# A change to a kernel

A Trainium2 kernel in Tile. Each change is traced through the code before it is run; then its result is given, and at the end why.

## The inputs

The reference program's inputs, by name, type and shape:

~~~text
L0_attn_x: float32 [1, 2048, 512]
L0_attn_Wq: float32 [2048, 512]
L0_attn_Wk: float32 [512, 512]
L0_attn_Wv: float32 [512, 512]
L0_attn_Wo: float32 [512, 2048]
L0_ffn_w_cls: float32 [64, 512]
L0_ffn_bias: float32 [64]
L0_ffn_w_gate_up: float32 [32, 512, 512]
L0_ffn_w_down: float32 [32, 256, 512]
~~~

## The kernel

This version passes the check below.

~~~python
from contextlib import ExitStack
import concourse.bass as bass
import concourse.tile as tile
from concourse import mybir
from concourse.bass import ts
from concourse.masks import make_identity
from concourse._compat import with_exitstack
F32 = mybir.dt.float32
I32 = mybir.dt.int32
BF16 = mybir.dt.bfloat16
AF = mybir.ActivationFunctionType
ALU = mybir.AluOpType
AX = mybir.AxisListType
PSUM = bass.MemoryType.PSUM
DRAM = bass.MemoryType.DRAM
P = 128
S = 2048
D = 512
H = 16
G = 4
R = H // G
HD = 128
SB = 512
NSB = S // SB
NC = SB // P
KD = D // P
E = 32
EZ = 64
TOPK = 8
CAP = 256
Q = 4
NQ = E // Q
SL = P // Q
C2 = SL + P
NCOL = 2 * E
FI = 256
NU = 10
AHEAD_W = 5
SCALE = 1.5
BIG = 16384.0
NONE = 4096
LISTED = S // P - 2
NS = (SL + P) * NCOL
XW = D + E
XR = S + P
@with_exitstack
def linattn_moe(
    ctx: ExitStack,
    tc: tile.TileContext,
    x: bass.AP,
    wqT: bass.AP,
    wkT: bass.AP,
    wvT: bass.AP,
    woT: bass.AP,
    wcT: bass.AP,
    bias: bass.AP,
    wgu: bass.AP,
    wdn: bass.AP,
    cosT: bass.AP,
    sinT: bass.AP,
    out: bass.AP,
):
    nc = tc.nc
    dram = ctx.enter_context(tc.tile_pool(name="dram", bufs=1, space=DRAM))
    const = ctx.enter_context(tc.tile_pool(name="const", bufs=1))
    rows = dram.tile([XR, XW], F32, name="rows")
    slots = [dram.tile([NS, 1], I32, name=f"slots{k}") for k in range(TOPK)]
    ident = const.tile([P, P], F32, name="ident")
    make_identity(nc, ident)
    causal = const.tile([P, P], F32, name="causal")
    nc.gpsimd.memset(causal, 1.0)
    nc.gpsimd.affine_select(
        out=causal, in_=causal, compare_op=ALU.is_ge, fill=0.0, base=0,
        pattern=[[1, P]], channel_multiplier=-1,
    )
    before = const.tile([P, P], F32, name="before")
    nc.gpsimd.memset(before, 1.0)
    nc.gpsimd.affine_select(
        out=before, in_=before, compare_op=ALU.is_gt, fill=0.0, base=0,
        pattern=[[1, P]], channel_multiplier=-1,
    )
    ones = const.tile([P, P], F32, name="ones")
    nc.gpsimd.memset(ones, 1.0)
    mhalf = const.tile([P, NC], F32, name="mhalf")
    nc.gpsimd.memset(mhalf, -0.5)
    off_e = const.tile([P, E], F32, name="off_e")
    nc.gpsimd.iota(off_e, pattern=[[-1, E]], base=int(BIG), channel_multiplier=0,
                   allow_small_or_imprecise_dtypes=True)
    places = const.tile([P, SL], F32, name="places")
    nc.gpsimd.iota(places, pattern=[[1, SL]], base=0, channel_multiplier=0,
                   allow_small_or_imprecise_dtypes=True)
    tok2 = const.tile([P, S // P, 2], BF16, name="tok2")
    nc.gpsimd.iota(tok2[:, :, 0], pattern=[[0, S // P]], base=0, channel_multiplier=1,
                   allow_small_or_imprecise_dtypes=True)
    nc.gpsimd.iota(tok2[:, :, 1], pattern=[[1, S // P]], base=-NONE // P, channel_multiplier=0,
                   allow_small_or_imprecise_dtypes=True)
    held = const.tile([P, NQ, 2], F32, name="held")
    nc.gpsimd.memset(held, 0.0)
    nobody_f = const.tile([P, NQ], F32, name="nobody_f")
    nc.gpsimd.iota(nobody_f, pattern=[[0, NQ]], base=S, channel_multiplier=1,
                   allow_small_or_imprecise_dtypes=True)
    ranks = const.tile([P, E], F32, name="ranks")
    nc.gpsimd.iota(ranks, pattern=[[1, NQ], [NQ, Q]], base=0, channel_multiplier=0,
                   allow_small_or_imprecise_dtypes=True)
    rank_b = const.tile([P, NQ], F32, name="rank_b")
    for j in range(Q):
        nc.gpsimd.iota(rank_b[ts(j, SL)], pattern=[[1, NQ]], base=NQ * j, channel_multiplier=0,
                       allow_small_or_imprecise_dtypes=True)
    number = const.tile([P, 1], F32, name="number")
    nc.gpsimd.iota(number, pattern=[[0, 1]], base=0, channel_multiplier=1,
                   allow_small_or_imprecise_dtypes=True)
    own = const.tile([2 * E, E], F32, name="own")
    nc.gpsimd.tensor_tensor(own, ident[: 2 * E, :E], ident[: 2 * E, E : 2 * E], ALU.add)
    placed = const.tile([2 * E, 2 * E], F32, name="placed")
    nc.gpsimd.memset(placed, 0.0)
    rank = const.tile([P, E], F32, name="rank")
    eids = const.tile([P, E], I32, name="eids")
    bits = const.tile([P, E // 2], F32, name="bits")
    nc.gpsimd.memset(bits[:, 0:1], 1.0)
    for i in (1, 2, 4, 8):
        nc.gpsimd.tensor_scalar(bits[:, i : 2 * i], bits[:, :i], float(2 ** i), None, ALU.mult)
    mine = const.tile([P, Q], F32, name="mine")
    nc.gpsimd.memset(mine, 0.0)
    for j in range(Q):
        nc.gpsimd.memset(mine[ts(j, SL), j : j + 1], 1.0)
    tok = const.tile([P, S // P], I32, name="tok")
    nc.gpsimd.iota(tok, pattern=[[P, S // P]], base=0, channel_multiplier=1)
    selcum = const.tile([P, E], F32, name="selcum")
    nc.gpsimd.memset(selcum, 0.0)
    bias_r = const.tile([P, EZ], F32, name="bias_r")
    wc = const.tile([P, KD, EZ], F32, name="wc")
    idx = const.tile([P, 2 * E], I32, name="idx")
    idx_m_f = const.tile([P, NQ], F32, name="idx_m_f")
    ai_last = const.tile([P, TOPK], I32, name="ai_last")
    flags = const.tile([P, 4], I32, name="flags")
    slots_v = [t.rearrange("(p j) o -> p (j o)", j=NCOL) for t in slots]
    units = ctx.enter_context(tc.tile_pool(name="units", bufs=NU))
    weights = {}
    more_units = []
    def load_pair(i):
        home = units if i % 5 < 3 else more_units[0]
        tag = "unit" if home is units else "more"
        vs = [nc.values_load(eids[0:1, n : n + 1], engines=[mybir.EngineType.SP], min_val=0, max_val=E - 1,
                             skip_runtime_bounds_check_because="places hold a permutation of the experts")
              for n in (2 * i, 2 * i + 1)]
        for n, v in zip((2 * i, 2 * i + 1), vs):
            gu = home.tile([P, KD, 2, FI // P, P], F32, tag=tag, name=f"gu_{n}")
            nc.sync.dma_start(out=gu.rearrange("p k a c f -> p k (a c f)"),
                              in_=wgu[bass.ds(v, 1)].rearrange("e (k p) f -> p (e k) f", p=P))
            weights[n] = gu
        dn = home.tile([P, 2, FI // P, D], F32, tag=tag, name=f"dn_{i}")
        for j, v in enumerate(vs):
            nc.sync.dma_start(out=dn[:, j], in_=wdn[bass.ds(v, 1)].rearrange("e (k p) f -> p (e k) f", p=P))
            weights[2 * i + j] = weights[2 * i + j], dn[:, j]
    def list_further(ch, ai):
        for k in range(TOPK):
            nc.gpsimd.indirect_dma_start(
                out=slots[k][:, :],
                out_offset=bass.IndirectOffsetOnAxis(ap=ai[:, k : k + 1], axis=0),
                in_=tok[:, ch : ch + 1],
                in_offset=None,
                bounds_check=NS - 1,
                oob_is_err=False,
            )
    with ExitStack() as ph:
        wts = ph.enter_context(tc.tile_pool(name="wts", bufs=1))
        blk = ph.enter_context(tc.tile_pool(name="blk", bufs=2))
        xnp = ph.enter_context(tc.tile_pool(name="xnp", bufs=1))
        qkp = ph.enter_context(tc.tile_pool(name="qkp", bufs=2))
        vap = ph.enter_context(tc.tile_pool(name="vap", bufs=NC))
        otp = ph.enter_context(tc.tile_pool(name="otp", bufs=G))
        stp = ph.enter_context(tc.tile_pool(name="stp", bufs=2))
        tmp = ph.enter_context(tc.tile_pool(name="tmp", bufs=2))
        sml = ph.enter_context(tc.tile_pool(name="sml", bufs=2))
        p_tr = ph.enter_context(tc.tile_pool(name="p_tr", bufs=2, space=PSUM))
        p_pj = ph.enter_context(tc.tile_pool(name="p_pj", bufs=2, space=PSUM))
        p_sc = ph.enter_context(tc.tile_pool(name="p_sc", bufs=1, space=PSUM))
        p_o = ph.enter_context(tc.tile_pool(name="p_o", bufs=2, space=PSUM))
        p_ms = ph.enter_context(tc.tile_pool(name="p_ms", bufs=1, space=PSUM))
        def load_block(sb):
            xs = blk.tile([P, NC, D], F32, tag="xs", name=f"xs_{sb}")
            if sb == 0:
                for c in range(NC):
                    nc.sync.dma_start(out=xs[:, c, :], in_=x[ts(c, P), :])
                first_weights()
            else:
                nc.sync.dma_start(out=xs, in_=x[ts(sb, SB), :].rearrange("(c p) d -> p c d", p=P))
            cs = blk.tile([P, SB], F32, tag="cs", name=f"cs_{sb}")
            nc.sync.dma_start(out=cs, in_=cosT[:, ts(sb, SB)])
            sn = blk.tile([P, SB], F32, tag="sn", name=f"sn_{sb}")
            nc.sync.dma_start(out=sn, in_=sinT[:, ts(sb, SB)])
            return xs, cs, sn
        wk = units.tile([P, KD, G * HD], F32, tag="unit", name="wk")
        wv = units.tile([P, KD, G * HD], F32, tag="unit", name="wv")
        wq = [units.tile([P, KD, R * HD], F32, tag="unit", name=f"wq_{g}") for g in range(G)]
        wo = [units.tile([P, R, D], F32, tag="unit", name=f"wo_{g}") for g in range(G)]
        def first_weights():
            nc.sync.dma_start(out=wk, in_=wkT.rearrange("(k p) o -> p k o", p=P))
            nc.sync.dma_start(out=wq[0], in_=wqT[:, ts(0, R * HD)].rearrange("(k p) o -> p k o", p=P))
        blocks = {0: load_block(0)}
        nc.sync.dma_start(out=wv, in_=wvT.rearrange("(k p) o -> p k o", p=P))
        for g in range(1, G):
            nc.sync.dma_start(out=wq[g], in_=wqT[:, ts(g, R * HD)].rearrange("(k p) o -> p k o", p=P))
        for g in range(G):
            nc.sync.dma_start(out=wo[g], in_=woT[ts(g, R * HD), :].rearrange("(h p) o -> p h o", p=P))
        nc.sync.dma_start(out=wc, in_=wcT.rearrange("(k p) o -> p k o", p=P))
        nc.sync.dma_start(out=bias_r, in_=bias.to_broadcast([P, EZ]))
        def rstd_of(var, n, name):
            v = sml.tile([P, n], F32, tag=f"lnv{n}", name=f"lnv_{name}")
            nc.vector.tensor_scalar(v, var, 1e-5, None, ALU.add)
            r = sml.tile([P, n], F32, tag=f"lnr{n}", name=f"lnr_{name}")
            rstd_of.last = nc.gpsimd.tensor_tensor(r, v, mhalf[:, :n], ALU.pow)
            return r
        def norm_block(sb):
            xs, _, _ = blocks[sb]
            mv = sml.tile([P, NC, 2], F32, tag="mv4", name=f"mv_{sb}")
            for c in range(NC):
                st = sml.tile([P, 6], F32, tag="st", name=f"st_{sb}_{c}")
                nc.vector.bn_stats(st, xs[:, c, :])
                nc.vector.bn_aggr(mv[:, c, :], st)
            rstd = rstd_of(mv[:, :, 1], NC, f"{sb}")
            xT = xnp.tile([P, KD, SB], F32, tag="xT", name=f"xT_{sb}")
            for c in range(NC):
                xn = tmp.tile([P, D], F32, tag="row", name=f"xn_{sb}_{c}")
                nc.vector.tensor_scalar(
                    xn, xs[:, c, :], mv[:, c, 0:1], rstd[:, c : c + 1], ALU.subtract, ALU.mult
                )
                pt = p_tr.tile([P, KD, P], F32, tag="tr", name=f"pxt_{sb}_{c}")
                for k in range(KD):
                    nc.tensor.transpose(pt[:, k, :], xn[:, ts(k, P)], ident)
                nc.scalar.copy(xT[:, :, ts(c, P)], pt)
            return xT
        def values(sb, c, xT):
            pv = p_pj.tile([P, G, HD], F32, tag="pj", name=f"pv_{sb}_{c}")
            pvf = pv.rearrange("p g d -> p (g d)")
            for k in range(KD):
                nc.tensor.matmul(pvf, lhsT=xT[:, k, ts(c, P)], rhs=wv[:, k, :],
                                 start=(k == 0), stop=(k == KD - 1))
            va = vap.tile([P, G, HD + 1], F32, tag="va", name=f"va_{sb}_{c}")
            nc.gpsimd.memset(va[:, :, HD : HD + 1], 1.0)
            nc.scalar.copy(va[:, :, :HD], pv)
            return va
        def rope_feature(dst, ps, sb, name):
            _, cs, sn = blocks[sb]
            b = tmp.tile([P, SB], F32, tag="rb", name=f"rb_{name}")
            hh = HD // 2
            nc.vector.tensor_tensor(dst, ps, cs, ALU.mult)
            nc.vector.tensor_tensor(b[:hh], ps[hh:], sn[hh:], ALU.mult)
            nc.vector.tensor_tensor(b[hh:], ps[:hh], sn[:hh], ALU.mult)
            nc.vector.tensor_tensor(dst, dst, b, ALU.add)
            nc.vector.tensor_scalar(b, dst, 0.0, None, ALU.min)
            nc.scalar.activation(b, b, AF.Exp)
            nc.vector.scalar_tensor_tensor(dst, dst, 0.0, b, ALU.max, ALU.add)
        def project(sb, g, xT):
            kT = qkp.tile([P, SB], F32, tag="kT", name=f"kT_{sb}_{g}")
            pk = p_pj.tile([P, SB], F32, tag="pj", name=f"pk_{sb}_{g}")
            for k in range(KD):
                nc.tensor.matmul(pk, lhsT=wk[:, k, ts(g, HD)], rhs=xT[:, k, :],
                                 start=(k == 0), stop=(k == KD - 1))
            rope_feature(kT, pk, sb, f"k{sb}_{g}")
            qT = qkp.tile([P, R, SB], F32, tag="qT", name=f"qT_{sb}_{g}")
            for r in range(R):
                pq = p_pj.tile([P, SB], F32, tag="pj", name=f"pq_{sb}_{g}_{r}")
                for k in range(KD):
                    nc.tensor.matmul(pq, lhsT=wq[g][:, k, ts(r, HD)], rhs=xT[:, k, :],
                                     start=(k == 0), stop=(k == KD - 1))
                rope_feature(qT[:, r, :], pq, sb, f"q{sb}_{g}_{r}")
            return kT, qT
        state = [None] * G
        def attend(sb, g, c, proj, va, oT):
            kT, qT = proj
            n = f"{sb}_{g}_{c}"
            cc = ts(c, P)
            psc = p_sc.tile([P, R, P], F32, tag="sc", name=f"psc_{n}")
            nc.tensor.matmul(psc, lhsT=kT[:, cc], rhs=qT[:, :, cc], start=True, stop=True)
            at = tmp.tile([P, R, P], F32, tag="at", name=f"at_{n}")
            nc.vector.tensor_tensor(at, psc, causal.unsqueeze(1).to_broadcast([P, R, P]), ALU.mult)
            old = state[g]
            osb = tmp.tile([P, R, HD], F32, tag="osb", name=f"osb_{n}")
            for j in range(R // 2):
                po = p_o.tile([P, 2, HD + 1], F32, tag="o", name=f"po_{n}_{j}")
                for i in range(2):
                    r = 2 * j + i
                    nc.tensor.matmul(po[:, i, :], lhsT=at[:, r, :], rhs=va[:, g, :],
                                     start=True, stop=(old is None))
                    if old is not None:
                        nc.tensor.matmul(po[:, i, :], lhsT=qT[:, r, cc], rhs=old,
                                         start=False, stop=True)
                den = sml.tile([P, 2], F32, tag="den", name=f"den_{n}_{j}")
                nc.vector.tensor_scalar(den, po[:, :, HD], 1e-6, None, ALU.add)
                nc.vector.reciprocal(den, den)
                for i in range(2):
                    nc.scalar.mul(osb[:, 2 * j + i, :], po[:, i, :HD], den[:, i : i + 1])
            if sb < NSB - 1 or c < NC - 1:
                pk = p_tr.tile([P, HD], F32, tag="tr", name=f"pk_{n}")
                nc.tensor.transpose(pk, kT[:, cc], ident)
                kk = tmp.tile([P, HD], F32, tag="kk", name=f"kk_{n}")
                nc.scalar.copy(kk, pk)
                pst = p_ms.tile([P, HD + 1], F32, tag="ms", name=f"pst_{n}")
                nc.tensor.matmul(pst, lhsT=kk, rhs=va[:, g, :], start=True, stop=True)
                new = stp.tile([P, HD + 1], F32, tag=f"st{g}", name=f"state_{n}")
                if old is None:
                    nc.vector.tensor_copy(new, pst)
                else:
                    nc.vector.tensor_tensor(new, pst, old, ALU.add)
                state[g] = new
            pt = p_tr.tile([P, R, P], F32, tag="tr", name=f"pot_{n}")
            for r in range(R):
                nc.tensor.transpose(pt[:, r, :], osb[:, r, :], ident)
            nc.vector.tensor_copy(oT[:, :, cc], pt)
        def output(sb, c, oTs, between=None):
            ch = sb * NC + c
            xs, _, _ = blocks[sb]
            px = p_pj.tile([P, D], F32, tag="pj", name=f"px_{ch}")
            for h in range(H):
                if between is not None and h == H // 2:
                    between()
                nc.tensor.matmul(px, lhsT=oTs[h // R][:, h % R, ts(c, P)], rhs=wo[h // R][:, h % R, :],
                                 start=(h == 0), stop=(h == H - 1))
            x1 = tmp.tile([P, D], F32, tag="row", name=f"x1_{ch}")
            nc.vector.tensor_tensor(x1, px, xs[:, c, :], ALU.add)
            tc.chain_iter_dep("out", nc.scalar.dma_start(out=out[ts(ch, P), :], in_=x1).ins)
            st = sml.tile([P, 6], F32, tag="st", name=f"st2_{ch}")
            nc.vector.bn_stats(st, x1)
            mv = sml.tile([P, 2], F32, tag="mv", name=f"mv2_{ch}")
            nc.vector.bn_aggr(mv, st)
            rstd = rstd_of(mv[:, 1:2], 1, f"2_{ch}")
            xw = tmp.tile([P, XW], F32, tag="xw", name=f"xw_{ch}")
            nc.vector.tensor_scalar(xw[:, :D], x1, mv[:, 0:1], rstd, ALU.subtract, ALU.mult)
            return xw
        def route(ch, xw):
            pt = p_tr.tile([P, KD, P], F32, tag="tr", name=f"prt_{ch}")
            for k in range(KD):
                nc.tensor.transpose(pt[:, k, :], xw[:, ts(k, P)], ident)
            xrT = tmp.tile([P, KD, P], F32, tag="osb", name=f"xrT_{ch}")
            nc.scalar.copy(xrT, pt)
            pl = p_ms.tile([P, EZ], F32, tag="ms", name=f"pl_{ch}")
            for k in range(KD):
                nc.tensor.matmul(pl, lhsT=xrT[:, k, :], rhs=wc[:, k, :],
                                 start=(k == 0), stop=(k == KD - 1))
            nmx = sml.tile([P, 1], F32, tag="nmx", name=f"nmx_{ch}")
            nc.vector.tensor_reduce(nmx, pl, AX.X, ALU.max, negate=True)
            sc = sml.tile([P, EZ], F32, tag="scr", name=f"scr_{ch}")
            nc.scalar.activation(sc, pl, AF.Exp, bias=nmx)
            sm = sml.tile([P, 1], F32, tag="sm", name=f"sm_{ch}")
            nc.vector.tensor_reduce(sm, sc, AX.X, ALU.add)
            nc.vector.reciprocal(sm, sm)
            nc.vector.tensor_scalar(sc, sc, sm, None, ALU.mult)
            sb_ = sml.tile([P, EZ], F32, tag="sbias", name=f"sbias_{ch}", bufs=1)
            nc.vector.tensor_tensor(sb_, sc, bias_r, ALU.add)
            t8 = sml.tile([P, TOPK], F32, tag="t8", name=f"t8_{ch}")
            nc.vector.max(out=t8, in_=sb_)
            rest = sml.tile([P, EZ], F32, tag="rest", name=f"rest_{ch}", bufs=1)
            nc.vector.match_replace(out=rest, in_to_replace=t8, in_values=sb_, imm_value=-3.0e38)
            sel = sml.tile([P, EZ], F32, tag="sel", name=f"sel_{ch}")
            nc.vector.tensor_tensor(sel, sb_, rest, ALU.not_equal)
            nc.vector.tensor_tensor(sc, sc, sel, ALU.mult)
            ws = sml.tile([P, 1], F32, tag="ws", name=f"ws_{ch}")
            nc.vector.tensor_reduce(ws, sc, AX.X, ALU.add)
            nc.vector.tensor_scalar(ws, ws, 1e-20, None, ALU.add)
            nc.vector.reciprocal(ws, ws)
            nc.vector.tensor_scalar(sc, sc, ws, SCALE, ALU.mult, ALU.mult)
            wz = sml.tile([P, 1], F32, tag="wz", name=f"wz_{ch}")
            nc.vector.tensor_reduce(wz, sc[:, E:], AX.X, ALU.add)
            nc.vector.tensor_scalar(wz, wz, 1.0, None, ALU.add)
            nc.vector.tensor_scalar(xw[:, D:], sc[:, :E], wz, None, ALU.mult)
            nc.scalar.dma_start(out=rows[ts(ch, P), :], in_=xw)
            pp = p_ms.tile([P, E], F32, tag="ms", name=f"pp_{ch}")
            nc.tensor.matmul(pp, lhsT=before, rhs=sel[:, :E], start=True, stop=False)
            nc.tensor.matmul(pp, lhsT=ones, rhs=selcum, start=False, stop=True)
            nc.vector.tensor_tensor(selcum, selcum, sel[:, :E], ALU.add)
            pos = sml.tile([P, E], F32, tag="pos", name=f"pos_{ch}")
            nc.vector.tensor_copy(pos, pp)
            if ch >= LISTED:
                free = sml.tile([P, E], F32, tag="hi", name=f"free_{ch}")
                nc.vector.tensor_scalar(free, sel[:, :E], -float(NONE), float(NONE), ALU.mult, ALU.add)
                nc.vector.tensor_tensor(free, pos, free, ALU.add)
                pf = p_ms.tile([E, P], F32, tag="ms", name=f"pf_{ch}")
                nc.tensor.transpose(pf, free, ident)
                fT = sml.tile([E, P], F32, tag="fT", name=f"fT_{ch}", bufs=1)
                nc.vector.tensor_copy(fT, pf)
                pn = p_ms.tile([P, E], F32, tag="ms", name=f"pn_{ch}")
                nc.tensor.matmul(pn, lhsT=fT, rhs=placed[:E, :E], start=True, stop=True)
                free = sml.tile([P, E], F32, tag="mi", name=f"at_place_{ch}")
                nc.vector.tensor_copy(free, pn)
                here = tmp.tile([P, E, SL], BF16, tag="rb", name=f"here_{ch}")
                ph_ = p_ms.tile([P, NQ, 2], F32, tag="ms", name=f"ph_{ch}")
                for i in range(2):
                    es = slice(i * E // 2, (i + 1) * E // 2)
                    nc.vector.tensor_tensor(here[:, es],
                                            free[:, es].unsqueeze(2).to_broadcast([P, E // 2, SL]),
                                            places.unsqueeze(1).to_broadcast([P, E // 2, SL]), ALU.is_equal)
                    for q in range(i * NQ // 2, (i + 1) * NQ // 2):
                        nc.tensor.matmul(ph_[:, q, :],
                                         lhsT=here[:, Q * q : Q * (q + 1), :].rearrange("p e s -> p (e s)"),
                                         rhs=tok2[:, ch, :], start=True, stop=True)
                nc.vector.tensor_tensor(held, held, ph_, ALU.add)
            hi = sml.tile([P, E], F32, tag="hi", name=f"hi_{ch}")
            nc.vector.tensor_scalar(hi, pos, float(C2), float(P * NCOL - E), ALU.is_ge, ALU.mult)
            ad = sml.tile([P, E], F32, tag="ad", name=f"ad_{ch}")
            nc.vector.scalar_tensor_tensor(ad, pos, -float(NCOL), off_e, ALU.mult, ALU.add)
            nc.vector.tensor_tensor(ad, ad, hi, ALU.add)
            ok = sml.tile([P, E], F32, tag="ok", name=f"ok_{ch}")
            nc.vector.scalar_tensor_tensor(ok, pos, float(CAP), sel[:, :E], ALU.is_lt, ALU.mult)
            nc.vector.tensor_tensor(ad, ad, ok, ALU.mult)
            a8 = sml.tile([P, TOPK], F32, tag="a8", name=f"a8_{ch}")
            nc.vector.max(out=a8, in_=ad)
            ai = ai_last
            if ch < S // P - 1:
                ai = sml.tile([P, TOPK], I32, tag="ai", name=f"ai_{ch}")
            nc.vector.tensor_scalar(ai, a8, -1.0, BIG, ALU.mult, ALU.add)
            return ch, ai
        def route_and_list(ch, xw):
            list_further(*route(ch, xw))
        def place():
            pc = p_ms.tile([P, E], F32, tag="ms", name="pc_so_far")
            nc.tensor.matmul(pc, lhsT=ones, rhs=selcum, start=True, stop=True)
            key = sml.tile([P, E], F32, tag="hi", name="key")
            nc.vector.scalar_tensor_tensor(key, pc, float(E), places, ALU.mult, ALU.subtract)
            mine_ = sml.tile([2 * E, E], F32, tag="mi", name="key_own")
            nc.vector.tensor_tensor(mine_, key[: 2 * E], own, ALU.mult)
            col = sml.tile([2 * E, 2], F32, tag="col", name="col", bufs=1)
            nc.vector.tensor_reduce(col[:, 0:1], mine_, AX.X, ALU.add)
            nc.vector.tensor_scalar(mine_, key[: 2 * E], col[:, 0:1], None, ALU.is_gt)
            nc.vector.tensor_reduce(col[:, 1:2], mine_, AX.X, ALU.add)
            for i in range(2):
                es = ts(i, E)
                nc.vector.tensor_scalar(placed[es, es], ranks[es], col[es, 1:2], None, ALU.is_equal)
            pr = p_ms.tile([P, 2, E], F32, tag="ms", name="p_rank")
            nc.tensor.matmul(pr[:, 0, :], lhsT=col[:E, 1:2].to_broadcast([E, P]), rhs=ident[:E, :E],
                             start=True, stop=True)
            nc.tensor.matmul(pr[:, 1, :], lhsT=number[:E].to_broadcast([E, P]), rhs=placed[:E, :E],
                             start=True, stop=True)
            nc.vector.tensor_copy(rank, pr[:, 0, :])
            nc.vector.tensor_copy(eids, pr[:, 1, :])
        def rows_so_far():
            idx_8b = tmp.tile([SL, TOPK, E], I32, tag="rb", name="idx_8b")
            for k in range(TOPK):
                nc.sync.dma_start(out=idx_8b[:, k, :], in_=slots_v[k][:SL, :E])
            low = sml.tile([SL, E], I32, tag="low", name="low", bufs=1)
            nc.vector.tensor_reduce(low, idx_8b.rearrange("s k e -> s e k"), AX.X, ALU.min)
            low_f = sml.tile([SL, E], F32, tag="hi", name="low_f")
            nc.vector.tensor_copy(low_f, low)
            pt = p_ms.tile([E, SL], F32, tag="ms", name="p_low")
            nc.tensor.transpose(pt, low_f, ident[:SL, :SL])
            lowT = sml.tile([E, Q, SL], F32, tag="fT", name="lowT", bufs=1)
            nc.vector.tensor_copy(lowT, pt.unsqueeze(1).to_broadcast([E, Q, SL]))
            pn = p_ms.tile([P, NQ, Q], F32, tag="ms", name="p_place")
            nc.tensor.matmul(pn, lhsT=lowT.rearrange("e j s -> e (j s)"), rhs=placed[:E, :E],
                             start=True, stop=True)
            part = sml.tile([P, NQ, Q], F32, tag="ad", name="part")
            nc.vector.tensor_tensor(part, pn, mine.unsqueeze(1).to_broadcast([P, NQ, Q]), ALU.mult)
            nc.vector.tensor_reduce(idx_m_f, part, AX.X, ALU.add)
        xTs = {0: norm_block(0)}
        nobody = tmp.tile([P, NCOL], I32, tag="kk", name="nobody")
        nc.gpsimd.iota(nobody, pattern=[[0, NCOL]], base=S, channel_multiplier=1)
        nothing = tmp.tile([SL, NCOL], I32, tag="kk", name="nothing")
        nc.gpsimd.iota(nothing, pattern=[[0, NCOL]], base=NONE, channel_multiplier=0)
        for t in slots_v:
            nc.gpsimd.dma_start(out=t[SL:], in_=nobody)
            nc.gpsimd.dma_start(out=t[:SL], in_=nothing)
        zeros = tmp.tile([P, XW], F32, tag="xw", name="zeros")
        nc.gpsimd.memset(zeros, 0.0)
        nc.gpsimd.dma_start(out=rows[S:XR, :], in_=zeros)
        projs = {(0, 0): project(0, 0, xTs[0])}
        oTs = {}
        waiting = []
        for sb in range(NSB):
            last = sb == NSB - 1
            if not last:
                blocks[sb + 1] = load_block(sb + 1)
            for g in range(G):
                if g == 0:
                    vas = [values(sb, c, xTs[sb]) for c in range(NC)]
                if g + 1 < G:
                    projs[sb, g + 1] = project(sb, g + 1, xTs[sb])
                elif not last:
                    xTs[sb + 1] = norm_block(sb + 1)
                    projs[sb + 1, 0] = project(sb + 1, 0, xTs[sb + 1])
                if last and g == 1:
                    place()
                if last and g == G - 1:
                    for i in range(2):
                        load_pair(i)
                oT = otp.tile([P, R, SB], F32, tag="oT", name=f"oT_{sb}_{g}")
                oTs[sb, g] = oT
                for c in range(NC):
                    attend(sb, g, c, projs[sb, g], vas[c], oT)
                    if g == G - 1:
                        if c != 1 and waiting:
                            route_and_list(*waiting.pop(0))
                        if c >= 1:
                            waiting.append((sb * NC + c - 1,
                                            output(sb, c - 1, [oTs[sb, i] for i in range(G)])))
            listed = []
            if last:
                rows_so_far()
            xw = output(sb, NC - 1, [oTs[sb, i] for i in range(G)],
                        (lambda: listed.append(route(*waiting.pop(0)))) if last else None)
            with tc.issue_after(rstd_of.last.ins):
                for one in listed:
                    list_further(*one)
            while waiting:
                route_and_list(*waiting.pop(0))
            if last:
                route(sb * NC + NC - 1, xw)
            else:
                waiting.append((sb * NC + NC - 1, xw))
        pc = p_ms.tile([E, 1], F32, tag="ms", name="pc")
        nc.tensor.matmul(pc, lhsT=selcum, rhs=ones[:, 0:1], start=True, stop=True)
        cnt = sml.tile([E, 1], F32, tag="cnt", name="cnt", bufs=1)
        nc.vector.tensor_copy(cnt, pc)
        pn = p_ms.tile([P, E], F32, tag="ms", name="pn")
        nc.tensor.matmul(pn, lhsT=cnt.to_broadcast([E, P]), rhs=placed[:E, :E], start=True, stop=True)
        big = sml.tile([P, 2, 2, E // 2], F32, tag="big", name="big")
        for i, n in enumerate((SL, C2)):
            nc.vector.tensor_scalar(big[:, i].rearrange("p a b -> p (a b)"), pn, float(n) + 0.5, None,
                                    ALU.is_ge)
        lanes = big[:, 0].rearrange("p a (b j) -> p (a b) j", j=Q)
        for j in range(Q - 2, -1, -1):
            nc.vector.tensor_tensor(lanes[:, :, j], lanes[:, :, j], lanes[:, :, j + 1], ALU.max)
        bigf = big.rearrange("p i a b -> p (i a) b")
        nc.vector.tensor_tensor(bigf, bigf, bits.unsqueeze(1).to_broadcast([P, 4, E // 2]), ALU.mult)
        bsum = sml.tile([P, 4], F32, tag="bsum", name="bsum")
        nc.vector.tensor_reduce(bsum, bigf, AX.X, ALU.add)
        nc.vector.tensor_copy(flags, bsum)
    more_units.append(ctx.enter_context(tc.tile_pool(name="more", bufs=6)))
    xgp = ctx.enter_context(tc.tile_pool(name="xgp", bufs=1))
    xep = ctx.enter_context(tc.tile_pool(name="xep", bufs=2))
    yp = ctx.enter_context(tc.tile_pool(name="yp", bufs=3))
    q_tr = ctx.enter_context(tc.tile_pool(name="q_tr", bufs=2, space=PSUM))
    q_gu = ctx.enter_context(tc.tile_pool(name="q_gu", bufs=2, space=PSUM))
    q_ta = ctx.enter_context(tc.tile_pool(name="q_ta", bufs=2, space=PSUM))
    q_y = ctx.enter_context(tc.tile_pool(name="q_y", bufs=2, space=PSUM))
    NF = FI // P
    M2 = CAP - C2
    EARLY = 3
    FIRST = 2
    idx8 = xgp.tile([P, TOPK, 2 * E], I32, name="idx8")
    idx_f = xgp.tile([P, NQ], F32, name="idx_f")
    idx_b = xgp.tile([P, NQ], I32, name="idx_b")
    idx_s = xgp.tile([P, NQ], I32, name="idx_s")
    same = xgp.tile([P, NQ, P], F32, name="same")
    _, words = nc.values_load_multi_w_load_instructions(
        flags[0:1, :], min_val=0, max_val=65535,
        skip_runtime_bounds_check_because="a sum of 16 different powers of two below 2^16",
    )
    def more(i, n):
        return (words[2 * i + n // 16] >> (n % 16)) & 1
    xg_b = [xgp.tile([P, XW], F32, name=f"xg_b{i}") for i in range(NQ)]
    xg_o = [xgp.tile([P, XW], F32, name=f"xg_o{i}") for i in range(2)]
    xg_t = [xgp.tile([P, XW], F32, name=f"xg_t{i}") for i in range(2)]
    xg_1 = [xgp.tile([P, XW], F32, name=f"xg_1{i}") for i in range(2)]
    xg_2 = xgp.tile([P, XW], F32, name="xg_2")
    xg_r = xgp.tile([P, XW], F32, name="xg_r")
    for t in xg_o + xg_t + xg_1 + [xg_2, xg_r]:
        nc.scalar.mul(t, ident[:, 0:1].to_broadcast([P, XW]), 0.0)
    nc.vector.scalar_tensor_tensor(idx_f, held[:, :, 1], float(P), held[:, :, 0], ALU.mult, ALU.add)
    nc.vector.scalar_tensor_tensor(idx_f, idx_f, float(NONE), idx_m_f, ALU.add, ALU.min)
    nc.vector.tensor_tensor(idx_f, idx_f, nobody_f, ALU.min)
    nc.vector.tensor_copy(idx_b, idx_f)
    def find_same():
        dup = xep.tile([P, NQ], F32, tag="dup", name="dup")
        for i in range(NQ // Q):
            pr = q_tr.tile([P, Q, P], F32, tag="tr", name=f"pr_{i}")
            for j in range(Q):
                q = i * Q + j
                nc.tensor.matmul(pr[:, j, :], lhsT=idx_f[:, q : q + 1].to_broadcast([P, P]), rhs=ident,
                                 start=True, stop=True)
            qs = slice(i * Q, (i + 1) * Q)
            nc.vector.tensor_tensor(same[:, qs, :], pr, idx_f[:, qs].unsqueeze(2).to_broadcast([P, Q, P]),
                                    ALU.is_equal)
            later = yp.tile([P, Q, P], F32, tag="z", name=f"later_{i}", bufs=2)
            nc.vector.tensor_tensor(later, same[:, qs, :], before.unsqueeze(1).to_broadcast([P, Q, P]),
                                    ALU.mult)
            nc.vector.tensor_reduce(dup[:, qs], later, AX.X, ALU.max)
        row = xep.tile([P, NQ], F32, tag="row", name="row")
        nc.vector.tensor_tensor(row, nobody_f, idx_f, ALU.subtract)
        nc.vector.tensor_tensor(row, row, dup, ALU.mult)
        nc.vector.tensor_tensor(row, row, idx_f, ALU.add)
        nc.vector.tensor_copy(idx_s, row)
    def column(n, i):
        return idx[:, i * E + n : i * E + n + 1]
    def gather(t, i, n):
        return nc.gpsimd.indirect_dma_start(
            out=t,
            out_offset=None,
            in_=rows[:, :],
            in_offset=bass.IndirectOffsetOnAxis(ap=i, axis=0),
            bounds_check=n - 1,
            oob_is_err=False,
        )
    def weight(xg, k, what, of, name):
        one = xep.tile([P, E], F32, tag="one", name=f"one_{name}")
        nc.vector.scalar_tensor_tensor(one[:k], what, of, xg[:k, D:], ALU.is_equal, ALU.mult)
        w = xep.tile([P, 1], F32, tag="w", name=f"w_{name}", bufs=4)
        nc.vector.tensor_reduce(w[:k], one[:k], AX.X, ALU.add)
        return w
    def scatter(y, i):
        one = nc.gpsimd.indirect_dma_start(
            out=out,
            out_offset=bass.IndirectOffsetOnAxis(ap=i, axis=0),
            in_=y,
            in_offset=None,
            bounds_check=S - 1,
            oob_is_err=False,
            compute_op=ALU.add,
        )
        tc.chain_iter_dep("out", one.ins)
    def transposed(n, xg, xeT, m):
        pt = q_tr.tile([P, KD, P], F32, tag="tr", name=f"pe_{n}")
        for k in range(KD):
            nc.tensor.transpose(pt[:, k, :], xg[:, ts(k, P)], ident)
        nc.vector.tensor_copy(xeT, pt[:, :, :m])
    def group_up(q):
        xg = xg_b[q]
        xeT = xep.tile([P, KD, P], F32, tag="xeT_b", name=f"xeT_b{q}")
        transposed(f"b{q}", xg, xeT, P)
        w = weight(xg, P, rank, rank_b[:, q : q + 1], f"b{q}")
        acts = []
        for c in range(NF):
            pu = q_gu.tile([P, 2, P], F32, tag="gu", name=f"pu_b{q}_{c}")
            for k in range(KD):
                for j in range(Q):
                    nc.tensor.matmul(pu[ts(j, SL)], lhsT=xeT[:, k, ts(j, SL)],
                                     rhs=weights[Q * q + j][0][:, k, :, c, :],
                                     start=(k == 0), stop=(k == KD - 1))
            act = xep.tile([P, P], F32, tag=f"act_b{c}", name=f"act_b{q}_{c}")
            nc.scalar.activation(act, pu[:, 0, :], AF.Silu)
            nc.vector.scalar_tensor_tensor(act, act, w, pu[:, 1, :], ALU.mult, ALU.mult)
            acts.append(act)
        return acts
    def group_down(q, acts):
        py = q_y.tile([P, D], F32, tag="y", name=f"py_b{q}")
        for c, act in enumerate(acts):
            pa = q_ta.tile([P, P], F32, tag="ta", name=f"pa_{q}_{c}")
            nc.tensor.transpose(pa, act, ident)
            aT = xep.tile([P, P], F32, tag="aT_b", name=f"aT_b{q}_{c}")
            nc.scalar.copy(aT, pa)
            for j in range(Q):
                nc.tensor.matmul(py[ts(j, SL), :], lhsT=aT[:, ts(j, SL)], rhs=weights[Q * q + j][1][:, c, :],
                                 start=(c == 0), stop=(c == NF - 1))
        y = yp.tile([P, D], F32, tag="y_b", name=f"y_b{q}", bufs=2)
        nc.vector.tensor_copy(y, py)
        ps = q_y.tile([P, D], F32, tag="y", name=f"ps_{q}")
        nc.tensor.matmul(ps, lhsT=same[:, q, :], rhs=y, start=True, stop=True)
        z = yp.tile([P, D], F32, tag="z", name=f"z_{q}", bufs=2)
        nc.scalar.copy(z, ps)
        scatter(z, idx_s[:, q : q + 1])
    def over(e, parts):
        n = f"{e}_{len(parts)}"
        of = float(e // Q + NQ * (e % Q))
        m = sum(k for _, k in parts)
        xeT = xep.tile([P, KD, P + M2], F32, tag="xeT", name=f"xeT_{n}")
        at = 0
        for i, (xg, k) in enumerate(parts):
            transposed(f"{n}_{i}", xg, xeT[:, :, at : at + k], k)
            at += k
        ws = [weight(xg, k, rank[:k], of, f"{n}_{i}") for i, (xg, k) in enumerate(parts)]
        aTs = []
        for c in range(NF):
            pu = q_gu.tile([P, 2, P + M2], F32, tag="gu", name=f"pu_{n}_{c}")
            for a in range(2):
                for k in range(KD):
                    nc.tensor.matmul(pu[:, a, :m], lhsT=weights[e][0][:, k, a, c, :], rhs=xeT[:, k, :m],
                                     start=(k == 0), stop=(k == KD - 1))
            aT = xep.tile([P, P + M2], F32, tag=f"aT{c}", name=f"aT_{n}_{c}")
            nc.scalar.activation(aT[:, :m], pu[:, 0, :m], AF.Silu)
            nc.vector.tensor_tensor(aT[:, :m], aT[:, :m], pu[:, 1, :m], ALU.mult)
            aTs.append(aT)
        at = 0
        pys = []
        for i, (xg, k) in enumerate(parts):
            pys.append(q_y.tile([P, D], F32, tag="y", name=f"py_{n}_{i}"))
        for c in range(NF):
            at = 0
            for py, (xg, k) in zip(pys, parts):
                nc.tensor.matmul(py[:k, :], lhsT=aTs[c][:, at : at + k], rhs=weights[e][1][:, c, :],
                                 start=(c == 0), stop=(c == NF - 1))
                at += k
        for i, (py, (xg, k)) in enumerate(zip(pys, parts)):
            y = yp.tile([P, D], F32, tag="y", name=f"y_{n}_{i}")
            if i:
                nc.vector.tensor_scalar(y[:k], py[:k], ws[i][:k], None, ALU.mult)
            else:
                nc.scalar.mul(y[:k], py[:k], ws[i][:k])
            scatter(y[:k], column(e, i)[:k])
    for i in range(2, AHEAD_W):
        load_pair(i)
    for q in range(EARLY):
        g = gather(xg_b[q], idx_b[:, q : q + 1], XR)
    with tc.issue_after(g.ins):
        list_further(S // P - 1, ai_last)
        for q in range(EARLY, NQ):
            gather(xg_b[q], idx_b[:, q : q + 1], XR)
    ahead = group_up(0)
    find_same()
    for q in range(FIRST):
        group_down(q, ahead)
        ahead = group_up(q + 1) if q + 1 < FIRST else None
    for k in range(TOPK):
        nc.scalar.dma_start(out=idx8[:, k, :], in_=slots_v[k][SL:])
    idx_e = xep.tile([P, 2 * E], I32, tag="idx_e", name="idx_e", bufs=1)
    nc.vector.tensor_reduce(idx_e, idx8.rearrange("p k c -> p c k"), AX.X, ALU.min)
    idx_ef = xep.tile([P, 2 * E], F32, tag="idx_ef", name="idx_ef", bufs=1)
    nc.vector.tensor_copy(idx_ef, idx_e)
    pi = q_ta.tile([2 * E, P], F32, tag="ta", name="p_idx")
    nc.tensor.transpose(pi, idx_ef, ident)
    idx_eT = xep.tile([2 * E, P], F32, tag="idx_eT", name="idx_eT", bufs=1)
    nc.vector.tensor_copy(idx_eT, pi)
    pi = q_ta.tile([P, 2 * E], F32, tag="ta", name="p_idx_n")
    nc.tensor.matmul(pi, lhsT=idx_eT, rhs=placed, start=True, stop=True)
    nc.vector.tensor_copy(idx, pi)
    def gather_first(q):
        gather(xg_o[q % 2], column(Q * q, 0), S)
        gather(xg_t[q % 2], column(Q * q, 1), S)
    def lane(q, j):
        n = Q * q + j
        with tc.If(more(0, n)):
            one = xg_1[q % 2] if j == 1 else xg_2
            if j > 1:
                gather(one, column(n, 0), S)
            gather(xg_r, column(n, 1), S)
            with tc.If(more(1, n)) as cond:
                over(n, [(one, P), (xg_r, M2)])
            with cond.Else():
                over(n, [(one, P)])
            if j + 1 < Q:
                lane(q, j + 1)
    gather_first(0)
    for q in range(NQ):
        if q < NQ - 1:
            now = [q] if q < NQ - 2 else [q, q + 1]
            for i in now:
                if i + 1 < NQ:
                    gather_first(i + 1)
                gather(xg_1[i % 2], column(Q * i + 1, 0), S)
                over(Q * i, [(xg_o[i % 2], P), (xg_t[i % 2], M2)])
            if q == NQ - 2:
                for i in now:
                    lane(i, 1)
        if ahead:
            group_down(q, ahead)
            ahead = None
        if FIRST <= q + 1 < NQ:
            ahead = group_up(q + 1)
        if q < NQ - 2:
            lane(q, 1)
        for i in range(2 * q, 2 * q + 2):
            if i + AHEAD_W < E // 2:
                load_pair(i + AHEAD_W)
def _rope_tables():
    import numpy as np
    inv = np.float32(1.0) / np.power(
        np.float32(10000.0), np.arange(0, HD, 2, dtype=np.float32) / np.float32(HD)
    )
    freqs = np.outer(inv.astype(np.float32), np.arange(S, dtype=np.float32))
    cos, sin = np.cos(freqs), np.sin(freqs)
    return (
        np.ascontiguousarray(np.concatenate([cos, cos], 0), dtype=np.float32),
        np.ascontiguousarray(np.concatenate([sin, -sin], 0), dtype=np.float32),
    )
def kernel(**inputs):
    import numpy as np
    import concourse.bacc as bacc
    from concourse.bass_utils import run_bass_kernel_spmd
    given = {name: np.asarray(a) for name, a in inputs.items()}
    cosT, sinT = _rope_tables()
    arrays = {
        "x": given["L0_attn_x"].reshape(S, D),
        "wqT": given["L0_attn_Wq"].T,
        "wkT": given["L0_attn_Wk"].T,
        "wvT": given["L0_attn_Wv"].T,
        "woT": given["L0_attn_Wo"].T,
        "wcT": given["L0_ffn_w_cls"].T,
        "bias": given["L0_ffn_bias"].reshape(1, EZ),
        "wgu": given["L0_ffn_w_gate_up"],
        "wdn": given["L0_ffn_w_down"],
        "cosT": cosT,
        "sinT": sinT,
    }
    arrays = {f"in_{name}_dram": np.ascontiguousarray(a) for name, a in arrays.items()}
    nc = bacc.Bacc("TRN2", target_bir_lowering=False, num_devices=1)
    args = [
        nc.dram_tensor(name, a.shape, mybir.dt.from_np(a.dtype), kind="ExternalInput").ap()
        for name, a in arrays.items()
    ]
    args.append(nc.dram_tensor("out_0_dram", (S, D), F32, kind="ExternalOutput").ap())
    with tile.TileContext(nc) as tc:
        linattn_moe(tc, *args)
    r = run_bass_kernel_spmd(nc, [arrays], core_ids=[0])
    return r.results[0]["out_0_dram"].reshape(1, S, D)
~~~

## The check

Each version is built for the chip and then run in the instruction-level simulator with its race detector on. The run must end, and the outputs must be finite and agree with the reference within bounds. A version can fail by a data race, a semaphore race, a deadlock, NaN or inf, wrong values, a read of memory that it has not written, or a refusal by the build. The simulator fills memory that was never written with NaN and refuses most reads of bytes that still belong to an earlier tile. Tile gives a tile its slot at its first write; tiles of one tag take their slots in the order in which the code first writes them, while other ready work may be reordered; a deadlock over slots is found when the kernel is built.

## Change 1, to the kernel above

~~~diff
--- before.py
+++ after.py
@@ -42,7 +42,18 @@
 LISTED = S // P - 2
 NS = (SL + P) * NCOL
 XW = D + E
+LATE = NQ - 2
 XR = S + P
+def place_of(r):
+    if r < NQ:
+        return r, 0
+    r -= NQ
+    n = NQ - LATE
+    if r < n * (Q - 1):
+        return LATE + r % n, 1 + r // n
+    r -= n * (Q - 1)
+    return r % LATE, 1 + r // LATE
+RANK = {place_of(r): r for r in range(E)}
 @with_exitstack
 def linattn_moe(
     ctx: ExitStack,
@@ -99,13 +110,17 @@
     nobody_f = const.tile([P, NQ], F32, name="nobody_f")
     nc.gpsimd.iota(nobody_f, pattern=[[0, NQ]], base=S, channel_multiplier=1,
                    allow_small_or_imprecise_dtypes=True)
-    ranks = const.tile([P, E], F32, name="ranks")
-    nc.gpsimd.iota(ranks, pattern=[[1, NQ], [NQ, Q]], base=0, channel_multiplier=0,
-                   allow_small_or_imprecise_dtypes=True)
+    ranks = const.tile([P, NQ, Q], F32, name="ranks")
     rank_b = const.tile([P, NQ], F32, name="rank_b")
     for j in range(Q):
-        nc.gpsimd.iota(rank_b[ts(j, SL)], pattern=[[1, NQ]], base=NQ * j, channel_multiplier=0,
-                       allow_small_or_imprecise_dtypes=True)
+        for qs in (slice(0, LATE), slice(LATE, NQ)):
+            step = RANK[qs.start + 1, j] - RANK[qs.start, j]
+            pattern = [[step, qs.stop - qs.start]]
+            nc.gpsimd.iota(ranks[:, qs, j], pattern=pattern, base=RANK[qs.start, j], channel_multiplier=0,
+                           allow_small_or_imprecise_dtypes=True)
+            nc.gpsimd.iota(rank_b[ts(j, SL), qs], pattern=pattern, base=RANK[qs.start, j],
+                           channel_multiplier=0, allow_small_or_imprecise_dtypes=True)
+    ranks = ranks.rearrange("p q j -> p (q j)")
     number = const.tile([P, 1], F32, name="number")
     nc.gpsimd.iota(number, pattern=[[0, 1]], base=0, channel_multiplier=1,
                    allow_small_or_imprecise_dtypes=True)
@@ -433,6 +448,7 @@
                              start=True, stop=True)
             nc.vector.tensor_copy(rank, pr[:, 0, :])
             nc.vector.tensor_copy(eids, pr[:, 1, :])
+            return col[:E, 1:2]
         def rows_so_far():
             idx_8b = tmp.tile([SL, TOPK, E], I32, tag="rb", name="idx_8b")
             for k in range(TOPK):
@@ -478,7 +494,7 @@
                     xTs[sb + 1] = norm_block(sb + 1)
                     projs[sb + 1, 0] = project(sb + 1, 0, xTs[sb + 1])
                 if last and g == 1:
-                    place()
+                    rank_e = place()
                 if last and g == G - 1:
                     for i in range(2):
                         load_pair(i)
@@ -508,17 +524,17 @@
                 waiting.append((sb * NC + NC - 1, xw))
         pc = p_ms.tile([E, 1], F32, tag="ms", name="pc")
         nc.tensor.matmul(pc, lhsT=selcum, rhs=ones[:, 0:1], start=True, stop=True)
-        cnt = sml.tile([E, 1], F32, tag="cnt", name="cnt", bufs=1)
-        nc.vector.tensor_copy(cnt, pc)
-        pn = p_ms.tile([P, E], F32, tag="ms", name="pn")
-        nc.tensor.matmul(pn, lhsT=cnt.to_broadcast([E, P]), rhs=placed[:E, :E], start=True, stop=True)
+        more_than = sml.tile([E, 2], F32, tag="more_than", name="more_than", bufs=1)
+        for i, n in enumerate((SL, C2)):
+            nc.vector.tensor_scalar(more_than[:, i : i + 1], pc, float(n) + 0.5, None, ALU.is_ge)
+        pn = p_ms.tile([P, 2, E], F32, tag="ms", name="pn")
+        for i, (op, tag) in enumerate(((ALU.is_le, "hi"), (ALU.is_equal, "mi"))):
+            of = sml.tile([E, E], F32, tag=tag, name=f"of_{i}")
+            nc.vector.tensor_scalar(of, places[:E], rank_e, None, op)
+            nc.tensor.matmul(pn[:, i, :], lhsT=more_than[:, i : i + 1].to_broadcast([E, P]), rhs=of,
+                             start=True, stop=True)
         big = sml.tile([P, 2, 2, E // 2], F32, tag="big", name="big")
-        for i, n in enumerate((SL, C2)):
-            nc.vector.tensor_scalar(big[:, i].rearrange("p a b -> p (a b)"), pn, float(n) + 0.5, None,
-                                    ALU.is_ge)
-        lanes = big[:, 0].rearrange("p a (b j) -> p (a b) j", j=Q)
-        for j in range(Q - 2, -1, -1):
-            nc.vector.tensor_tensor(lanes[:, :, j], lanes[:, :, j], lanes[:, :, j + 1], ALU.max)
+        nc.vector.tensor_scalar(big.rearrange("p i a b -> p i (a b)"), pn, 0.5, None, ALU.is_ge)
         bigf = big.rearrange("p i a b -> p (i a) b")
         nc.vector.tensor_tensor(bigf, bigf, bits.unsqueeze(1).to_broadcast([P, 4, E // 2]), ALU.mult)
         bsum = sml.tile([P, 4], F32, tag="bsum", name="bsum")
@@ -545,15 +561,14 @@
         flags[0:1, :], min_val=0, max_val=65535,
         skip_runtime_bounds_check_because="a sum of 16 different powers of two below 2^16",
     )
-    def more(i, n):
-        return (words[2 * i + n // 16] >> (n % 16)) & 1
+    def more(i, r):
+        return (words[2 * i + r // 16] >> (r % 16)) & 1
     xg_b = [xgp.tile([P, XW], F32, name=f"xg_b{i}") for i in range(NQ)]
     xg_o = [xgp.tile([P, XW], F32, name=f"xg_o{i}") for i in range(2)]
     xg_t = [xgp.tile([P, XW], F32, name=f"xg_t{i}") for i in range(2)]
-    xg_1 = [xgp.tile([P, XW], F32, name=f"xg_1{i}") for i in range(2)]
-    xg_2 = xgp.tile([P, XW], F32, name="xg_2")
+    xg_n = [xgp.tile([P, XW], F32, name=f"xg_n{i}") for i in range(3)]
     xg_r = xgp.tile([P, XW], F32, name="xg_r")
-    for t in xg_o + xg_t + xg_1 + [xg_2, xg_r]:
+    for t in xg_o + xg_t + xg_n + [xg_r]:
         nc.scalar.mul(t, ident[:, 0:1].to_broadcast([P, XW]), 0.0)
     nc.vector.scalar_tensor_tensor(idx_f, held[:, :, 1], float(P), held[:, :, 0], ALU.mult, ALU.add)
     nc.vector.scalar_tensor_tensor(idx_f, idx_f, float(NONE), idx_m_f, ALU.add, ALU.min)
@@ -649,7 +664,7 @@
         scatter(z, idx_s[:, q : q + 1])
     def over(e, parts):
         n = f"{e}_{len(parts)}"
-        of = float(e // Q + NQ * (e % Q))
+        of = float(RANK[e // Q, e % Q])
         m = sum(k for _, k in parts)
         xeT = xep.tile([P, KD, P + M2], F32, tag="xeT", name=f"xeT_{n}")
         at = 0
@@ -714,41 +729,50 @@
     def gather_first(q):
         gather(xg_o[q % 2], column(Q * q, 0), S)
         gather(xg_t[q % 2], column(Q * q, 1), S)
-    def lane(q, j):
-        n = Q * q + j
-        with tc.If(more(0, n)):
-            one = xg_1[q % 2] if j == 1 else xg_2
-            if j > 1:
-                gather(one, column(n, 0), S)
-            gather(xg_r, column(n, 1), S)
-            with tc.If(more(1, n)) as cond:
-                over(n, [(one, P), (xg_r, M2)])
+    def number_of(r):
+        q, j = place_of(r)
+        return Q * q + j
+    def gather_rank(r):
+        gather(xg_n[r % 3], column(number_of(r), 0), S)
+    def reload(n):
+        v = nc.values_load(eids[0:1, n : n + 1], engines=[mybir.EngineType.SP], min_val=0, max_val=E - 1,
+                           skip_runtime_bounds_check_because="places hold a permutation of the experts")
+        gu = units.tile([P, KD, 2, FI // P, P], F32, tag="unit", name=f"gu_again_{n}")
+        nc.sync.dma_start(out=gu.rearrange("p k a c f -> p k (a c f)"),
+                          in_=wgu[bass.ds(v, 1)].rearrange("e (k p) f -> p (e k) f", p=P))
+        dn = units.tile([P, 2, FI // P, D], F32, tag="unit", name=f"dn_again_{n}")
+        nc.sync.dma_start(out=dn[:, 0], in_=wdn[bass.ds(v, 1)].rearrange("e (k p) f -> p (e k) f", p=P))
+        weights[n] = gu, dn[:, 0]
+    def further(r):
+        n = number_of(r)
+        with tc.If(more(0, r)):
+            if n // Q < LATE:
+                reload(n)
+            with tc.If(more(1, r)) as cond:
+                gather(xg_r, column(n, 1), S)
+                over(n, [(xg_n[r % 3], P), (xg_r, M2)])
             with cond.Else():
-                over(n, [(one, P)])
-            if j + 1 < Q:
-                lane(q, j + 1)
+                over(n, [(xg_n[r % 3], P)])
+            if r + 3 < E:
+                gather_rank(r + 3)
+            if r + 1 < E:
+                further(r + 1)
     gather_first(0)
     for q in range(NQ):
-        if q < NQ - 1:
-            now = [q] if q < NQ - 2 else [q, q + 1]
-            for i in now:
-                if i + 1 < NQ:
-                    gather_first(i + 1)
-                gather(xg_1[i % 2], column(Q * i + 1, 0), S)
-                over(Q * i, [(xg_o[i % 2], P), (xg_t[i % 2], M2)])
-            if q == NQ - 2:
-                for i in now:
-                    lane(i, 1)
+        if q + 1 < NQ:
+            gather_first(q + 1)
+        over(Q * q, [(xg_o[q % 2], P), (xg_t[q % 2], M2)])
         if ahead:
             group_down(q, ahead)
             ahead = None
         if FIRST <= q + 1 < NQ:
             ahead = group_up(q + 1)
-        if q < NQ - 2:
-            lane(q, 1)
         for i in range(2 * q, 2 * q + 2):
             if i + AHEAD_W < E // 2:
                 load_pair(i + AHEAD_W)
+    for r in range(NQ, NQ + 3):
+        gather_rank(r)
+    further(NQ)
 def _rope_tables():
     import numpy as np
     inv = np.float32(1.0) / np.power(
~~~

### Trace

1. Hunks in order.
 - `LATE` = 6, `place_of`, `RANK`: Python only.
 - `ranks` becomes `[P, NQ, Q]`; it and `rank_b` are filled by split iotas, and `ranks` is then flattened.
 - `place` returns `col[:E, 1:2]`, kept as `rank_e`.
 - Flags: `cnt` and the max chain go. `more_than`, `of_0` (tag hi), `of_1` (tag mi) and a `[P, 2, E]` `pn` (tag ms, PSUM) come in.
 - `more(i, r)` is indexed by rank. `xg_1`/`xg_2` become three `xg_n`.
 - `over` takes `of` from `RANK`.
 - `lane` is replaced by `gather_rank`, `reload` (tag unit, two tiles) and recursive `further`. The main loop loses its `now` grouping.

2. Is `place_of` a bijection? r=0..7 give (r,0). r=8..13 give (6,1),(7,1),(6,2),(7,2),(6,3),(7,3). r=14..31 give (0,1)..(5,1), (0,2)..(5,2), (0,3)..(5,3). That is 8+6+18 = 32 distinct places.

3. Do the iotas reproduce it? j=0: places 0..5 have base 0, step 1; places 6,7 have base 6, step 1. j=1: base 14, step 1 over six; base 8, step 1 over two. j=3: base 26 over six (26..31); base 12 over two. Every element of `ranks` is written: 4 × (6+2) = 32 columns. `rank_b[ts(j, SL), qs]` starts at partitions 0, 32, 64, 96 and gets the same numbers. The flattened index is q*4+j, which matches place n = `Q * q + j`. `placed[es, es]` and `ranks[es]` are still both `[E, E]`.

4. Does every reader of a rank agree? `rank` holds the rank of the expert in each router column. `group_up` compares it with `rank_b[:, q]`, and `over` with `RANK[e // Q, e % Q]`. For e=25 that is RANK[6,1] = 8, as in step 3. `eids` and `idx` come from `placed`, so they are indexed by place, and `column(number_of(r), ...)` passes a place.

5. Is `rank_e` still alive? `col` has its own tag with `bufs=1` and is made once; `sml` stays open until after the flags. Column 1 is written by the `tensor_reduce` over rows 0..63, and rows 0..31 are taken. No other tile takes those bytes.

6. Flags. `pc` is `[E, 1]` in PSUM, and both `more_than` columns are read from it before `pn` is first written in the single ms slot. `places[:E]` is `[32, 32]` since SL = 32. `of_0[e, r]` = (r <= rank of e), so `pn[:, 0, r]` counts experts of rank >= r with more than 32 tokens. `of_1` picks rank r exactly against C2 = 160.

7. Two groups share the `pn` bank. Could the second `start` spoil the first? The Trainium skill's PSUM page says `first_mm` clears the bits of the bank and leaves the data. The first group is one finished matmul, so nothing further accumulates there. Columns 0..31 keep their sums.

8. Packing: `big` as `p i (a b)` is `[P, 2, 32]`, matching `pn`. Flattened by `(i a)`, word 2i + r//16 holds bit r%16, as `more` decodes. r=8 reads word 0 bit 8; r=31 reads word 1 bit 15. All 2 x 32 columns are written by the one `tensor_scalar`.

9. Can nesting skip an expert? `more(0, r)` is a suffix test, hence non-increasing in r. If it is false at r=20, no rank >= 20 has more than SL tokens. A rank fixed early by `place` may disagree with the final counts, but the suffix count covers that. Ranks 0..7 run `over` unconditionally with 128+96 rows, which with SL makes 256 = CAP. `more(1, r)` picks the second part for that rank alone.

10. Gather buffers. Before `further(8)`, ranks 8, 9, 10 fill `xg_n[2]`, `[0]`, `[1]`. In `further(8)`, `over` reads `xg_n[2]`, then rank 11 is gathered into `[2]`. r=28 gathers rank 31 into `[1]`; r=29 gathers none. Each buffer is read as its rank's before being overwritten, with Tile tracking the WAR. Rows whose index is S+p are skipped by the bounds, but the buffers were zeroed first by `nc.scalar.mul`, so they hold zeros or earlier finite rows, and `scatter` skips the same rows. `xg_r` is gathered inside the branch that uses it.

11. Are weights still resident in the main loop? Pairs with i%5 in {0,1,2} use units (10 slots), the others `more` (6). At the end of q=0, pairs 5 and 6 enter: `gu_10` takes the tenth slot and the rest take those of pairs 0 and 1, whose last readers, `over(0)` and group 0, come earlier in the code. At the end of q=3, units holds 10, 11, 12 = 9 tiles, pair 7 being finished. At the end of q=5 pair 15 enters while only 12 is needed. Pairs 13 and 14 fill `more`, replacing 8 and 9, which served q=4. `group_up(7)` at q=6 needs 14 and 15, loaded at the ends of q=4 and q=5.

12. Ranks 8..13 use places 25..27 and 29..31: pairs 12..15, resident by step 11. Does anything evict them first? The first `reload` is at r=14, where number_of is 1 and 1//4 < 6. It comes after `further(13)`'s `over` in the code. Units then has at least four slots whose readers are finished.

13. Could the reloads deadlock over slots? Each takes two tiles, read only by that rank's `over` in either branch. By r=31 there are 36 tiles, and each wait falls on readers placed earlier in the code; none falls on a later tile.

14. Is `reload` complete? `gu_again` has the shape of `gu`, written whole. `dn_again` is written only in `[:, 0]`, and `weights[n]` exposes exactly `dn[:, 0]`; half 1 has no reader. The loads precede the inner If, so both branches see them. `eids` was written by `place`. The DMAs are plain fp32 on SP. `further` makes a distinct name per n.

15. Sharing of `out`: every scatter still passes through `chain_iter_dep("out", ...)`, including those in the Ifs. Indices within one scatter of `over` belong to one expert, so no in-bounds token repeats, as the Trainium skill's DMA page demands for accumulating scatters.

16. Space: xg tiles were 2+2+2+1+1 = 8 and are 2+2+3+1 = 8. `more_than` is 4 bytes wider than `cnt`; hi and mi keep their maximum size. `pn` is 256 bytes in one bank.

17. Weighing: the riskiest access is the weight load inside 24-deep Ifs, overwriting unit slots. It is closed by reloads starting only at r=14, after ranks 8..13 have read pairs 12..15, and by the pool's release tracking. How many registers the deep nest costs is not shown. No fault was found, so the forecast is a pass, with residual risk in the builder's handling of that nest.

Verdict before the run: it passes the check (chance of passing: 82 in 100).

### Result

The version deadlocked.

~~~text
DeadlockException: Deadlock detected!
Tile gu_again_1_8460 (needed by I-7676, BassTileConditionalBlock from kernel.py::748) is waiting for a slot of tag 'unit' of pool 'units' (bufs=10); only 5 of that tag's slots are held (by dn_12_6954, dn_15_7281, gu_25_6952, gu_30_7277, gu_31_7279), but this control-flow block can't start until as many are free as its body uses.
If the tiles on a line above must be live at the same time, raise bufs= for their tag or give some of them another tag.
  line 813, in kernel: with tile.TileContext(nc) as tc:
~~~

## Trying a fix

The waiting item is a conditional block whose body contains `gu_again_1`. Of the 10 `unit` slots, five are held, by `gu_25`, `dn_12`, `gu_30`, `gu_31` and `dn_15`. Ranks 8, 10, 11 and 13 stand at places 25, 30, 27 and 31 or 26; more exactly, `place_of` gives 25, 29, 26, 30, 27, 31 for ranks 8 to 13. Places 25, 30 and 31 read these five tiles inside `further(8)`, yet that same block nests ranks 14 to 31 with 18 x 2 = 36 `reload` tiles. That block could start, but the block of rank 9 nested in it waits: `gu_25` and `dn_12` stay held though it does not read them, and the five free slots and the three held by tiles that it reads are fewer than its body uses. The recursion that joins both parts set this off. A repair must end the block of rank 13 before the reloads begin. Another tag of 8 KiB tiles would cost scarce SBUF, so the chain is cut at rank 14.

~~~diff
--- before.py
+++ after.py
@@ -744,4 +744,5 @@
         nc.sync.dma_start(out=dn[:, 0], in_=wdn[bass.ds(v, 1)].rearrange("e (k p) f -> p (e k) f", p=P))
         weights[n] = gu, dn[:, 0]
+    AGAIN = NQ + (NQ - LATE) * (Q - 1)
     def further(r):
         n = number_of(r)
@@ -756,5 +757,5 @@
             if r + 3 < E:
                 gather_rank(r + 3)
-            if r + 1 < E:
+            if r + 1 < E and r + 1 != AGAIN:
                 further(r + 1)
     gather_first(0)
@@ -774,4 +775,5 @@
         gather_rank(r)
     further(NQ)
+    further(AGAIN)
 def _rope_tables():
     import numpy as np
~~~

The first block now writes no `unit` tile, so its five held tiles can be freed before the second starts. `more(0, 14)` is a suffix test, so a true value implies that ranks 8 to 13 ran and gathered ranks 14 to 16. No space is added. The remaining risk is how the builder counts 36 reload tiles in nested blocks against 10 slots, and 18 nested register loads. Temporary tags already rotate through nested blocks, which favours a pass. Chance of passing: 77 in 100.

The patched version passed the check.

The run confirms that cutting the chain at rank 14 lets the build finish and the check pass; the patched version was not run on a chip. The patch cures the fault and keeps the change, giving up only the single nest. "Ranks 8, 10, 11 and 13 stand at places 25, 30, 27 and 31 or 26" is wrong: they are 25, 26, 30 and 31. "A repair must end the block" is too strong: a body needing at most the five free slots would also do.

## Why change 1 failed

The rule comes from the message: a control-flow block cannot start until as many slots of a tag as its body uses are free, the slots that its own tiles already hold counted in. The pass also shows that the 36 reload tiles do not ask for 36 free slots, since the second block starts with ten at most. Before the change `load_pair` was called only outside every `tc.If`, so the lanes took no `unit` slot.

On a chip. The build stops while the instructions are being ordered, so no program exists and nothing reaches a chip.

The trace in hindsight. Step 13 went wrong: "each wait falls on readers placed earlier in the code; none falls on a later tile." It treated the reloads as separate instructions that could wait in turn, although they belong to one block whose slots must be free before it starts.

Step 12 shares the fault. "Units then has at least four slots whose readers are finished" holds at r=14 in code order, but the last readers of pair 12's `gu_25` and `dn_12`, and of all three tiles of pair 15, lie inside the block. At its entry they are unfinished.

The nesting of `further(r + 1)` inside `tc.If(more(0, r))`, with `units.tile` in `reload`, showed both sides. Step 13 had the 36 tiles and never looked at the slots free at entry. Step 17 named these loads as the riskiest access, then closed them on the same argument. In the patched version the argument of step 12 holds at the entry of the second block, because the first has ended. The recounts of steps 2, 10 and 11 hold.

To carry over. When a change creates pool tiles inside control-flow blocks such as nested `tc.If`s, count for each of these blocks the tiles of that tag that its whole nested body uses, and compare them with the slots that at its entry are free or held by tiles used in it. The count stops at the tag's `bufs`: the 36 reload tiles do not ask for 36 free slots. Tiles written before the block and not used in it, whose last reader is after it, count as held.
